# A change to a kernel

A Trainium2 kernel in Tile. Each change is traced through the code before it is run; then its result is given, and at the end why.

## The reference

~~~python
import numpy as np
import jax
import jax.numpy as jnp
def _softmax(x, axis=-1):
    return jax.nn.softmax(x, axis=axis)
def _gelu(x):
    return jax.nn.gelu(x, approximate=True)
def _silu(x):
    return jax.nn.silu(x)
def _sigmoid(x):
    return jax.nn.sigmoid(x)
def _layernorm(x, axis=-1, eps=1e-5):
    m = jnp.mean(x, axis=axis, keepdims=True)
    v = jnp.var(x, axis=axis, keepdims=True)
    return (x - m) / jnp.sqrt(v + eps)
def _scatter_add(tgt, idx, src, axis=0):
    return tgt.at[idx].add(src)
def _segment_sum(src, seg, n):
    return jax.ops.segment_sum(src, seg, n)
kernel_name = 'mk_adj_preln_d1_adj_1024_03d2e8'
def setup_inputs(seed: int = 0):
    np.random.seed(seed)
    _w = jnp.asarray
    def _rec_inputs():
        import jax
        import jax.numpy as jnp
        _gk = jax.random.key(seed)
        x = 7.22e-05 + 1 * jax.random.normal(jax.random.fold_in(_gk, 1), (3327, 1024), jnp.float32)
        _a = jax.random.bernoulli(jax.random.fold_in(_gk, 2), 0.00240457, (3327, 3327))
        _a = jnp.logical_or(_a, jnp.swapaxes(_a, -1, -2))
        _a = jnp.logical_or(_a, jnp.eye(3327, dtype=bool))
        adj = _a.astype(jnp.int32)
        return x, adj
    x, adj = _rec_inputs()
    def _L0_gnn_setup():
        import jax, jax.numpy as jnp
        import numpy as np
        N, D, O = (8192, 1024, 1024)
        key = jax.random.key(seed)
        ks = jax.random.split(key, 6)
        s = 1.0 / np.sqrt(D)
        x = jax.random.normal(ks[0], (N, D), dtype=jnp.float32)
        adj = jax.random.randint(ks[1], (N, N), 0, 2, dtype=jnp.int32)
        Wf = jax.random.normal(ks[2], (D, D), dtype=jnp.float32) * s
        Wg = jax.random.normal(ks[3], (D, D), dtype=jnp.float32) * s
        W = jax.random.normal(ks[4], (D, O), dtype=jnp.float32) * s
        bf = jnp.zeros((D,), dtype=jnp.float32)
        bg = jnp.zeros((D,), dtype=jnp.float32)
        bW = jnp.zeros((O,), dtype=jnp.float32)
        return {'x': x, 'adj': adj, 'Wf': Wf, 'bf': bf, 'Wg': Wg, 'bg': bg, 'W': W, 'bW': bW}
    _L0_gnn_all = _L0_gnn_setup()
    _L0_gnn_in = {k: v for k, v in _L0_gnn_all.items() if k in ('Wf', 'bf', 'Wg', 'bg', 'W', 'bW', )}
    del _L0_gnn_all
    return {
        "x": x,
        "adj": adj,
        "L0_gnn_Wf": _L0_gnn_in["Wf"],
        "L0_gnn_bf": _L0_gnn_in["bf"],
        "L0_gnn_Wg": _L0_gnn_in["Wg"],
        "L0_gnn_bg": _L0_gnn_in["bg"],
        "L0_gnn_W": _L0_gnn_in["W"],
        "L0_gnn_bW": _L0_gnn_in["bW"],
    }
def reference(x, adj, L0_gnn_Wf, L0_gnn_bf, L0_gnn_Wg, L0_gnn_bg, L0_gnn_W, L0_gnn_bW):
    import jax
    import jax.numpy as jnp
    def _L0_gnn_ref(x, adj, Wf, bf, Wg, bg, W, bW):
        import jax, jax.numpy as jnp
        import numpy as np
        N, D, O = (8192, 1024, 1024)
        NEG = jnp.float32(-9000000000000000.0)
        f = x @ Wf + bf
        g = x @ Wg + bg
        e = jax.nn.relu(f @ g.T)
        scores = jnp.where(adj > 0, e, NEG)
        attention = jax.nn.softmax(scores, axis=1)
        x_W = x @ W + bW
        return attention @ x_W
    h = jnp.maximum(_layernorm(x, axis=-1), 0.0)
    x = x + _L0_gnn_ref(h, adj, L0_gnn_Wf, L0_gnn_bf, L0_gnn_Wg, L0_gnn_bg, L0_gnn_W, L0_gnn_bW)
    return x
~~~

## The kernel

This version passes the check below.

~~~python
from contextlib import ExitStack
import concourse.bass as bass
import concourse.tile as tile
from concourse import mybir
from concourse.masks import make_identity, make_lower_triangular, make_upper_triangular
from concourse._compat import with_exitstack
FP = mybir.dt.float32
I32 = mybir.dt.int32
AF = mybir.ActivationFunctionType
ALU = mybir.AluOpType
AX = mybir.AxisListType
PSUM = bass.MemoryType.PSUM
DRAM = bass.MemoryType.DRAM
NEG = -9000000000000000.0
BIG = 3.0e38
EPS = 1e-5
BF = mybir.dt.bfloat16
SEG = 16
KM = 40
KL = 24
MORE = 2
NBIN = 48
CAPS = [37, 25, 23, 22, 21, 21, 20, 20, 19, 19, 18, 18, 17, 17, 17, 16, 16, 15, 15, 15, 14, 14, 13, 13, 12, 11]
ORDER = [24, *range(24), 25]
ONE_CHUNK = 16
AHEAD = 3
LAG = 4
@with_exitstack
def dense_path(
    ctx: ExitStack,
    tc: tile.TileContext,
    x: bass.AP,
    adj: bass.AP,
    Wf: bass.AP,
    bf: bass.AP,
    Wg: bass.AP,
    bg: bass.AP,
    W: bass.AP,
    bW: bass.AP,
    out: bass.AP,
):
    nc = tc.nc
    N, D = x.shape
    O = W.shape[1]
    P = 128
    CB = 512
    KD = D // P
    NT = (N + P - 1) // P
    NB = (N + CB - 1) // CB
    TPB = CB // P
    OH = O // CB
    R = 2
    def rows(t):
        return min(P, N - t * P)
    def cols(b):
        return min(CB, N - b * CB)
    const = ctx.enter_context(tc.tile_pool(name="const", bufs=1))
    big = ctx.enter_context(tc.tile_pool(name="big", bufs=1))
    dram = ctx.enter_context(tc.tile_pool(name="dram", bufs=1, space=DRAM))
    ident = const.tile([P, P], FP, name="ident")
    make_identity(nc, ident)
    eps = const.tile([P, 1], FP, name="eps")
    nc.gpsimd.memset(eps, EPS)
    bf_sb = const.tile([P, KD], FP, name="bf_sb")
    bg_sb = const.tile([P, KD], FP, name="bg_sb")
    T = [big.tile([P, KD, cols(b)], FP, name=f"T{b}") for b in range(NB)]
    xw_d = [dram.tile([rows(t), O], FP, name=f"xw_d{t}") for t in range(NT)]
    fT_d = [dram.tile([P, KD, rows(t)], FP, name=f"fT_d{t}") for t in range(NT)]
    with tc.tile_pool(name="weights", bufs=2) as wpool:
        def load_weight(w, name):
            w_sb = wpool.tile([P, KD, w.shape[1]], FP, tag="w", name=name)
            for k in range(KD):
                nc.gpsimd.dma_start(w_sb[:, k, :], w[k * P : (k + 1) * P, :])
            return w_sb
        with tc.tile_pool(name="ln", bufs=3) as ln, tc.tile_pool(name="lnc", bufs=1) as lnc, tc.tile_pool(
            name="p_tr", bufs=3, space=PSUM
        ) as p_tr, tc.tile_pool(name="p_xw", bufs=4, space=PSUM) as p_xw:
            bW_sb = lnc.tile([P, O], FP, name="bW_sb")
            def normed_T(t):
                n = rows(t)
                xt = ln.tile([P, D], FP, name="xt")
                nc.sync.dma_start(xt[:n], x[t * P : t * P + n, :])
                st = ln.tile([P, D // CB, 6], FP, name="st")
                for c in range(D // CB):
                    nc.vector.bn_stats(st[:n, c, :], xt[:n, c * CB : (c + 1) * CB])
                mv = ln.tile([P, 2], FP, name="mv")
                nc.vector.bn_aggr(mv[:n], st[:n])
                rstd = ln.tile([P, 1], FP, name="rstd")
                nc.scalar.activation(rstd[:n], mv[:n, 1:2], AF.Sqrt, bias=eps[:n])
                nc.vector.reciprocal(rstd[:n], rstd[:n])
                nc.vector.tensor_scalar(
                    xt[:n], xt[:n], mv[:n, 0:1], rstd[:n], op0=ALU.subtract, op1=ALU.mult
                )
                b, c0 = t // TPB, (t % TPB) * P
                for k0 in range(0, KD, 4):
                    ps = p_tr.tile([P, 4, P], FP, name="ps_tr")
                    for k in range(4):
                        nc.tensor.transpose(
                            ps[:, k, :n], xt[:n, (k0 + k) * P : (k0 + k + 1) * P], ident[:n, :n]
                        )
                    nc.scalar.activation(T[b][:, k0 : k0 + 4, c0 : c0 + n], ps[:, :, :n], AF.Relu)
            def xw_rows(t):
                n = rows(t)
                b, c0 = t // TPB, (t % TPB) * P
                xw = ln.tile([P, O], FP, name="xw")
                for o in range(OH):
                    ps = p_xw.tile([P, CB], FP, name="ps_xw")
                    for k in range(KD):
                        nc.tensor.matmul(
                            ps[:n],
                            T[b][:, k, c0 : c0 + n],
                            W_sb[:, k, o * CB : (o + 1) * CB],
                            start=(k == 0),
                            stop=(k == KD - 1),
                        )
                    nc.vector.tensor_add(
                        xw[:n, o * CB : (o + 1) * CB], ps[:n], bW_sb[:n, o * CB : (o + 1) * CB]
                    )
                nc.sync.dma_start(xw_d[t], xw[:n])
            W_sb = load_weight(W, "W_sb")
            nc.gpsimd.dma_start(bW_sb, bass.AP(tensor=bW.tensor, offset=bW.offset, ap=[[0, P], [1, O]]))
            nc.gpsimd.dma_start(bf_sb, bf.rearrange("(k p) -> p k", p=P))
            nc.gpsimd.dma_start(bg_sb, bg.rearrange("(k p) -> p k", p=P))
            Wf_sb = load_weight(Wf, "Wf_sb")
            normed_T(0)
            for t in range(NT):
                if t + 1 < NT:
                    normed_T(t + 1)
                xw_rows(t)
        with tc.tile_pool(name="stage", bufs=2) as stage, tc.tile_pool(
            name="p_fg", bufs=8, space=PSUM
        ) as p_fg:
            def project_T(b, w_sb, bias):
                n = cols(b)
                s = stage.tile([P, KD, CB], FP, name="s")
                for d in range(KD):
                    ps = p_fg.tile([P, CB], FP, name="ps_fg")
                    for k in range(KD):
                        nc.tensor.matmul(
                            ps[:, :n],
                            w_sb[:, k, d * P : (d + 1) * P],
                            T[b][:, k, :],
                            start=(k == 0),
                            stop=(k == KD - 1),
                        )
                    nc.scalar.activation(s[:, d, :n], ps[:, :n], AF.Identity, bias=bias[:, d : d + 1])
                return s
            for b in range(NB):
                s = project_T(b, Wf_sb, bf_sb)
                for t in range(b * TPB, min(NT, (b + 1) * TPB)):
                    c0 = (t % TPB) * P
                    nc.sync.dma_start(fT_d[t], s[:, :, c0 : c0 + rows(t)])
            Wg_sb = load_weight(Wg, "Wg_sb")
            for b in range(NB):
                s = project_T(b, Wg_sb, bg_sb)
                nc.vector.tensor_copy(T[b], s[:, :, : cols(b)])
    fpool = ctx.enter_context(tc.tile_pool(name="fT", bufs=2))
    spool = ctx.enter_context(tc.tile_pool(name="scores", bufs=2))
    ptpool = ctx.enter_context(tc.tile_pool(name="PT", bufs=1))
    apool = ctx.enter_context(tc.tile_pool(name="adj", bufs=3))
    mpool = ctx.enter_context(tc.tile_pool(name="limit", bufs=2))
    xwpool = ctx.enter_context(tc.tile_pool(name="xw", bufs=4))
    opool = ctx.enter_context(tc.tile_pool(name="res", bufs=2))
    small = ctx.enter_context(tc.tile_pool(name="small", bufs=4))
    p_s = ctx.enter_context(tc.tile_pool(name="p_s", bufs=2, space=PSUM))
    p_t = ctx.enter_context(tc.tile_pool(name="p_t", bufs=2, space=PSUM))
    p_o = ctx.enter_context(tc.tile_pool(name="p_o", bufs=1, space=PSUM))
    def attention(t):
        n = rows(t)
        fT = fpool.tile([P, KD, P], FP, name="fT")
        nc.sync.dma_start(fT[:, :, :n], fT_d[t])
        S = spool.tile([P, N], FP, name="S")
        mx = small.tile([P, NB], FP, name="mx")
        for b in range(NB):
            w = cols(b)
            a = apool.tile([P, CB], I32, name="a")
            nc.gpsimd.dma_start(a[:n, :w], adj[t * P : t * P + n, b * CB : b * CB + w])
            lim = mpool.tile([P, CB], FP, name="lim")
            nc.vector.tensor_scalar(lim[:n, :w], a[:n, :w], 0.0, BIG, op0=ALU.is_gt, op1=ALU.mult)
            nc.vector.tensor_scalar(lim[:n, :w], lim[:n, :w], NEG, None, op0=ALU.add)
            ps = p_s.tile([P, CB], FP, name="ps_s")
            for k in range(KD):
                nc.tensor.matmul(
                    ps[:n, :w], fT[:, k, :n], T[b][:, k, :], start=(k == 0), stop=(k == KD - 1)
                )
            sb = S[:n, b * CB : b * CB + w]
            nc.vector.scalar_tensor_tensor(sb, ps[:n, :w], 0.0, lim[:n, :w], op0=ALU.max, op1=ALU.min)
            nc.vector.tensor_reduce(mx[:n, b : b + 1], sb, AX.X, ALU.max)
        nmx = small.tile([P, 1], FP, name="nmx")
        nc.vector.tensor_reduce(nmx[:n], mx[:n], AX.X, ALU.max, negate=True)
        rs = small.tile([P, 1], FP, name="rs")
        nc.scalar.activation(S[:n], S[:n], AF.Exp, bias=nmx[:n], accum_out=rs[:n])
        nc.vector.reciprocal(rs[:n], rs[:n])
        return S, rs
    def transpose(t, S, PT):
        n = rows(t)
        c0 = (t % R) * P
        for g, j0 in enumerate(range(0, NT, 4)):
            js = range(j0, min(NT, j0 + 4))
            ps = p_t.tile([P, 4, P], FP, name="ps_t")
            for j in js:
                nc.tensor.transpose(
                    ps[: rows(j), j - j0, :n], S[:n, j * P : j * P + rows(j)], ident[:n, :n]
                )
            full = sum(rows(j) == P for j in js)
            for m, i0, i1 in ((P, 0, full), (rows(js[-1]), full, len(js))):
                if i1 > i0:
                    to, of = PT[:m, j0 + i0 : j0 + i1, c0 : c0 + n], ps[:m, i0:i1, :n]
                    if g % 2:
                        nc.scalar.copy(to, of)
                    else:
                        nc.vector.tensor_copy(to, of)
    def output(ts, PT, rss):
        acc = {
            (t, o): p_o.tile([P, CB], FP, name=f"acc{t % R}_{o}") for t in ts for o in range(OH)
        }
        for j in range(NT):
            m = rows(j)
            xw = xwpool.tile([P, O], FP, name="xw2")
            nc.sync.dma_start(xw[:m], xw_d[j])
            for t in ts:
                n = rows(t)
                c0 = (t % R) * P
                for o in range(OH):
                    nc.tensor.matmul(
                        acc[t, o][:n],
                        PT[:m, j, c0 : c0 + n],
                        xw[:m, o * CB : (o + 1) * CB],
                        start=(j == 0),
                        stop=(j == NT - 1),
                    )
        for t in ts:
            n = rows(t)
            r = opool.tile([P, O], FP, name="r")
            nc.gpsimd.dma_start(r[:n], x[t * P : t * P + n, :])
            for o in range(OH):
                ro = r[:n, o * CB : (o + 1) * CB]
                nc.vector.scalar_tensor_tensor(
                    ro, acc[t, o][:n], rss[t][:n], ro, op0=ALU.mult, op1=ALU.add
                )
            nc.gpsimd.dma_start(out[t * P : t * P + n, :], r[:n])
    S, rss = {}, {}
    PT = None
    for t in range(NT + 1):
        if t < NT:
            S[t], rss[t] = attention(t)
        if t:
            u = t - 1
            if u % R == 0:
                PT = ptpool.tile([P, NT, R * P], FP, name="PT")
            transpose(u, S[u], PT)
            if u % R == R - 1 or u == NT - 1:
                output(range(u - u % R, u + 1), PT, rss)
@with_exitstack
def edge_path(ctx: ExitStack, tc: tile.TileContext, x, adj, Wf, bf, Wg, bg, W, bW, out, flag):
    nc = tc.nc
    N, D = x.shape
    O = W.shape[1]
    P = 128
    CB = 512
    KD = D // P
    QB = 342
    QW = 3 * QB
    NT = (N + P - 1) // P
    OH = O // CB
    SW = -(-N // SEG)
    PW = KL + 1
    def rows(t):
        return min(P, N - t * P)
    def pieces(t):
        n = rows(t)
        m = n - n % 16
        return [(0, m), (m, n - m)] if 0 < m < n else [(0, n)]
    const = ctx.enter_context(tc.tile_pool(name="const", bufs=1))
    wts = ctx.enter_context(tc.tile_pool(name="wts", bufs=1))
    dram = ctx.enter_context(tc.tile_pool(name="dram", bufs=1, space=DRAM))
    hd = dram.tile([N, D], FP, name="hd")
    pd = dram.tile([N, PW], I32, name="pd")
    cd = dram.tile([N, SEG * 8], FP, name="cd")
    ident = const.tile([P, P], FP, name="ident")
    make_identity(nc, ident)
    iotak = const.tile([P, KM], FP, name="iotak")
    nc.gpsimd.iota(iotak, pattern=[[1, KM]], base=0, channel_multiplier=0, allow_small_or_imprecise_dtypes=True)
    bads = const.tile([P, 3], FP, name="bads")
    nc.gpsimd.memset(bads, 0.0)
    perm = const.tile([P, NT], I32, name="perm")
    final = const.tile([P, 1], I32, name="final")
    A_sb = wts.tile([P, KD, QW], FP, name="A_sb")
    vb = wts.tile([P, QW], FP, name="vb")
    with ExitStack() as part1:
        pool1 = lambda name, bufs, **kw: part1.enter_context(tc.tile_pool(name=name, bufs=bufs, **kw))
        c1 = pool1("c1", 1)
        wrow = pool1("wrow", 2)
        wT = pool1("wT", 2)
        ln = pool1("ln", 6)
        lnj = pool1("lnj", 1)
        kpool = pool1("key", 5)
        cpool = pool1("cand", 2)
        candp = pool1("candp", 4)
        p_tr = pool1("p_tr", 2, space=PSUM)
        p_mm = pool1("p_mm", 4, space=PSUM)
        p_c = pool1("p_c", 1, space=PSUM)
        eps = c1.tile([P, 1], FP, name="eps")
        nc.gpsimd.memset(eps, EPS)
        HW = SEG // 2 * SW
        iotaj = c1.tile([P, HW], FP, name="iotaj")
        nc.gpsimd.iota(iotaj, pattern=[[1, HW]], base=1, channel_multiplier=0, allow_small_or_imprecise_dtypes=True)
        iotap = c1.tile([P, P], FP, name="iotap")
        nc.gpsimd.iota(iotap, pattern=[[1, P]], base=0, channel_multiplier=0, allow_small_or_imprecise_dtypes=True)
        held = p_c.tile([P, NBIN + KL + SEG * 8], FP, name="held")
        iotad, lst, pos = held[:, :NBIN], held[:, NBIN : NBIN + KL], held[:, NBIN + KL :]
        nc.vector.tensor_copy(iotad, iotap[:, :NBIN])
        part = c1.tile([P, 1], FP, name="part_no")
        nc.gpsimd.iota(part, pattern=[[0, 1]], base=0, channel_multiplier=1, allow_small_or_imprecise_dtypes=True)
        tri = c1.tile([P, P], BF, name="tri")
        make_upper_triangular(nc, tri, val=1.0, diag=False)
        low = c1.tile([P, P], BF, name="low")
        make_lower_triangular(nc, low, val=1.0, diag=True)
        onesd = c1.tile([P, NBIN], FP, name="onesd")
        nc.gpsimd.memset(onesd, 1.0)
        pay = c1.tile([P, NT, PW], I32, name="pay")
        deg = pay.bitcast(FP)[:, :, KL]
        half = c1.tile([P, 1], FP, name="half")
        cnt = c1.tile([P, NT], FP, name="cnt")
        rp = c1.tile([P, NT], FP, name="rp")
        oh = c1.tile([P, NT, NBIN], BF, name="oh")
        nc.gpsimd.memset(deg, 1.0)
        nc.gpsimd.memset(cnt, 1.0)
        nc.gpsimd.memset(rp, float(P * 2 * NT))
        nc.gpsimd.memset(oh[:, NT - 1, :], 0.0)
        pre = p_c.tile([P, NBIN], FP, name="pre")
        rs, xs, stats, cands = {}, {}, {}, {}
        def load(t):
            n = rows(t)
            r = rs[t] = kpool.tile([P, N], FP, name="r")
            xt = xs[t] = ln.tile([P, D], FP, name="xt")
            for b, m in pieces(t):
                nc.sync.dma_start(r.bitcast(I32)[b : b + m], adj[t * P + b : t * P + b + m, :])
            for b, m in pieces(t):
                nc.sync.dma_start(xt[b : b + m], x[t * P + b : t * P + b + m, :])
        def degrees(t):
            n, r = rows(t), rs[t]
            a = r.bitcast(I32)
            for i, (b, e) in enumerate([(0, HW), (HW, N)] if t >= NT - 2 else [(0, N)]):
                to = deg[:n, t : t + 1] if not i else half[:n]
                nc.scalar.activation(r[:n, b:e], a[:n, b:e], AF.Sign, accum_out=to)
                if i:
                    nc.scalar.activation(deg[:n, t : t + 1], deg[:n, t : t + 1], AF.Identity, bias=half[:n])
        def keys(t):
            n, r = rows(t), rs[t]
            for b, e in ((0, HW), (HW, N)):
                nc.gpsimd.tensor_mul(r[:n, b:e], r[:n, b:e], iotaj[:n, : e - b])
        def measured(t):
            n, xt = rows(t), xs[t]
            stats[t] = ln.tile([P, 1], FP, name="nmr"), ln.tile([P, 1], FP, name="rstd")
            if t % 2:
                st = lnj.tile([P, D // CB, 6], FP, name="st")
                for c in range(D // CB):
                    nc.vector.bn_stats(st[:n, c, :], xt[:n, c * CB : (c + 1) * CB])
                xs[t, 0] = mv = ln.tile([P, 2], FP, name="mv")
                nc.vector.bn_aggr(mv[:n], st[:n])
        def rooted(t):
            n, xt = rows(t), xs[t]
            nmr, rstd = stats[t]
            if t % 2:
                mv = xs[t, 0]
                nc.scalar.activation(nmr[:n], mv[:n, 0:1], AF.Copy, scale=-1.0)
                nc.scalar.activation(rstd[:n], mv[:n, 1:2], AF.Sqrt, bias=eps[:n])
            else:
                sums = lnj.tile([P, 2], FP, name="sums")
                j = lnj.tile([P, D], BF, name="lnj")
                nc.scalar.activation(j[:n], xt[:n], AF.Copy, accum_out=sums[:n, 0:1])
                nc.scalar.activation(nmr[:n], sums[:n, 0:1], AF.Copy, scale=-1.0 / D)
                j = lnj.tile([P, D], BF, name="lnj")
                nc.scalar.activation(j[:n], xt[:n], AF.Square, bias=nmr[:n], accum_out=sums[:n, 1:2])
                nc.scalar.activation(rstd[:n], sums[:n, 1:2], AF.Sqrt, bias=eps[:n], scale=1.0 / D)
        def inverted(t):
            rstd = stats[t][1]
            nc.vector.reciprocal(rstd[: rows(t)], rstd[: rows(t)])
        def scaled(t):
            n, xt = rows(t), xs[t]
            nmr, rstd = stats[t]
            nc.scalar.activation(nmr[:n], nmr[:n], AF.Copy, scale=rstd[:n])
            nc.scalar.activation(xt[:n], xt[:n], AF.Relu, bias=nmr[:n], scale=rstd[:n])
            for b, m in pieces(t):
                nc.scalar.dma_start(hd[t * P + b : t * P + b + m, :], xt[b : b + m])
        def left(t):
            for b, m in pieces(t):
                nc.scalar.dma_start(cd[t * P + b : t * P + b + m, :], cands[t][b : b + m])
        def edges(t):
            n, r = rows(t), rs[t]
            cand = cands[t] = candp.tile([P, SEG * 8], FP, name="cand")
            for s in range(SEG):
                nc.vector.max(cand[:n, s * 8 : s * 8 + 8], r[:n, s * SW : min(N, (s + 1) * SW)])
            nc.vector.tensor_scalar(
                pos[:n], cand[:n], 0.0, None, op0=ALU.is_gt, op1=ALU.add, accum_out=cnt[:n, t : t + 1]
            )
            upper = slice(SEG // 2 * 8, None)
            nc.vector.scalar_tensor_tensor(
                cand[:n, upper], pos[:n, upper], float(HW), cand[:n, upper], op0=ALU.mult, op1=ALU.add
            )
            for i in range(0, KL, 8):
                nc.vector.max(lst[:n, i : i + 8], cand[:n])
                if i + 8 < KL:
                    nc.vector.match_replace(cand[:n], lst[:n, i : i + 8], cand[:n], 0.0)
            nc.vector.tensor_scalar(pay[:n, t, :KL], lst[:n], 1.0, -1.0, op0=ALU.max, op1=ALU.add)
            nc.vector.tensor_scalar(oh[:n, t, :], iotad[:n], deg[:n, t : t + 1], None, op0=ALU.is_equal)
        def counted(t):
            n = rows(t)
            nc.tensor.matmul(pre, tri, oh[:, t, :], start=(t == 0), stop=False, skip_group_check=True)
            hit = cpool.tile([P, NBIN], FP, name="hit")
            nc.vector.scalar_tensor_tensor(
                hit[:n], pre[:n], 1.0, oh[:n, t, :], op0=ALU.mult, op1=ALU.mult, accum_out=rp[:n, t : t + 1]
            )
            nc.tensor.matmul(pre, low, oh[:, t, :], start=False, stop=(t == NT - 1), skip_group_check=True)
        def store_lists(t0, t1):
            full = min(t1, N // P)
            if full > t0:
                nc.scalar.dma_start(
                    pd[t0 * P : full * P, :].rearrange("(t p) k -> p t k", p=P), pay[:, t0:full, :]
                )
            if t1 > full:
                for b, m in pieces(full):
                    nc.scalar.dma_start(pd[full * P + b : full * P + b + m, :], pay[b : b + m, full, :])
        WgT = c1.tile([P, KD, QW], FP, name="WgT")
        bfT = c1.tile([P, KD], FP, name="bfT")
        bgT = c1.tile([P, KD], FP, name="bgT")
        nc.gpsimd.memset(WgT[:, :, D:], 0.0)
        nc.gpsimd.dma_start(bfT, bf.rearrange("(k p) -> p k", p=P))
        nc.gpsimd.dma_start(bgT, bg.rearrange("(k p) -> p k", p=P))
        nc.gpsimd.tensor_copy(WgT[:, :, D], bgT)
        emptied = []
        def empty(which):
            for e in [e for e in emptied if which(e)]:
                emptied.remove(e)
                e[2]()
        def transposed(t, to, wr):
            for g in range(0, KD, 4):
                ps = p_tr.tile([P, 4, P], FP, name="ps_tr")
                for k in range(4):
                    nc.tensor.transpose(ps[:, k, :], wr[:, (g + k) * P : (g + k + 1) * P], ident)
                emptied.append((t, to, lambda g=g, ps=ps: nc.scalar.copy(to[:, g : g + 4, :], ps)))
        def making_A():
            WfTs = {}
            def load_Wf(t, c):
                WfTs[c] = WfT = wT.tile([P, KD, P], FP, name="WfT")
                if c == KD:
                    nc.scalar.copy(WfT, bfT[:, :, None].to_broadcast([P, KD, P]))
                    return
                wr = wrow.tile([P, D], FP, name="wr")
                nc.sync.dma_start(wr, Wf[c * P : (c + 1) * P, :])
                transposed(t, WfT, wr)
            def product(t, c, o):
                empty(lambda e: e[1] is WfTs[c])
                ps = p_mm.tile([P, CB], FP, name="ps_A")
                for k in range(KD):
                    nc.tensor.matmul(
                        ps[:, :QB], WfTs[c][:, k, :], WgT[:, k, o : o + QB], start=(k == 0), stop=(k == KD - 1)
                    )
                to = A_sb[:, c, o : o + QB] if c < KD else vb[:, o : o + QB]
                emptied.append((t + 1, ps, lambda: nc.scalar.copy(to, ps[:, :QB])))
            load_Wf((yield), 0)
            for c in range(KD + 1):
                product((yield), c, 0)
                product((yield), c, QB)
                if c < KD:
                    load_Wf((yield), c + 1)
                product((yield), c, 2 * QB)
        making, steps = making_A(), 0
        next(making)
        NSTEP, T0, T1 = 4 * (KD + 1), KD // 2, NT - 1
        for i in range(NT + 3):
            empty(lambda e: e[0] < i)
            if i < NT:
                load(i)
                if i < T0:
                    for c in (2 * i, 2 * i + 1):
                        wr = wrow.tile([P, D], FP, name="wr")
                        nc.sync.dma_start(wr, Wg[c * P : (c + 1) * P, :])
                        transposed(i, WgT[:, :, c * P : (c + 1) * P], wr)
                degrees(i)
                keys(i)
                measured(i)
            late = NT - 2
            if i - 3 < late and i >= 3:
                scaled(i - 3)
            if i >= NT:
                for t in range(late, NT) if i == NT else ():
                    inverted(t)
                    scaled(t)
            if i < NT and (i % 2 == 0 or i >= late):
                rooted(i)
            if i and (i - 1) % 2 and i - 1 < late:
                rooted(i - 1)
            if i and i <= NT:
                edges(i - 1)
                if i - 1 < late:
                    inverted(i - 1)
            if i >= 3:
                left(i - 3)
            if i > LAG and i <= NT:
                counted(i - 1 - LAG)
            if i >= 7 and i % 4 == 3:
                store_lists(i - 7, i - 3)
            while T0 <= i < T1 and steps * (T1 - T0) < NSTEP * (i + 1 - T0):
                try:
                    making.send(i)
                except StopIteration:
                    pass
                steps += 1
        for t in range(NT - LAG, NT):
            counted(t)
        store_lists(24, NT)
        caps = c1.tile([P, NT], FP, name="caps")
        for i, cap in enumerate(CAPS):
            nc.gpsimd.memset(caps[:, i : i + 1], float(cap))
        incl = c1.tile([P, NBIN], FP, name="incl")
        nc.vector.tensor_tensor_scan(incl, onesd, pre, 0.0, op0=ALU.mult, op1=ALU.add)
        nc.vector.tensor_scalar(incl, incl, -1.0, float(N), op0=ALU.mult, op1=ALU.add)
        above = kpool.tile([P, N], FP, name="r")[:, : NT * NBIN].rearrange("p (t d) -> p t d", d=NBIN)
        nc.vector.tensor_mul(above, oh, incl[:, None, :].to_broadcast([P, NT, NBIN]))
        rank = c1.tile([P, NT], FP, name="rank")
        nc.vector.tensor_reduce(rank, above, AX.X, ALU.add)
        ranki = c1.tile([P, NT], I32, name="ranki")
        nc.vector.tensor_add(ranki, rank, rp)
        lo = c1.tile([P, NT], I32, name="lo")
        nc.vector.tensor_scalar(lo, ranki, P - 1, None, op0=ALU.bitwise_and)
        hi = c1.tile([P, NT], I32, name="hi")
        nc.vector.tensor_scalar(hi, ranki, 7, None, op0=ALU.logical_shift_right)
        ohp = kpool.tile([P, N], FP, name="r").bitcast(BF)[:, : NT * P].rearrange("p (t d) -> p t d", d=P)
        nc.vector.tensor_tensor(
            ohp, lo[:, :, None].to_broadcast([P, NT, P]), iotap[:, None, :].to_broadcast([P, NT, P]), op=ALU.is_equal
        )
        ohs = c1.tile([P, NT, NT], BF, name="ohs")
        nc.vector.tensor_tensor(
            ohs, hi[:, :, None].to_broadcast([P, NT, NT]), iotap[:, None, :NT].to_broadcast([P, NT, NT]), op=ALU.is_equal
        )
        place = c1.tile([P, NT, 2, NT], BF, name="place")
        nc.vector.tensor_tensor(
            place[:, :, 0, :], ohs, iotap[:, :NT, None].to_broadcast([P, NT, NT]), op=ALU.mult
        )
        nc.vector.tensor_scalar(place[:, :, 1, :], ohs, part, None, op0=ALU.mult)
        ps = p_mm.tile([P, CB], FP, name="ps_A")
        for t in range(NT):
            nc.tensor.matmul(
                ps[:, : 2 * NT], ohp[:, t, :], place[:, t, :, :].rearrange("p a s -> p (a s)"),
                start=(t == 0), stop=(t == NT - 1),
            )
        tens = c1.tile([P, NT], FP, name="tens")
        nc.vector.tensor_copy(tens, ps[:, NT : 2 * NT])
        nc.vector.scalar_tensor_tensor(tens, ps[:, :NT], float(P), tens, op0=ALU.mult, op1=ALU.add)
        nc.vector.tensor_scalar(perm, tens, float(N - 1), None, op0=ALU.min)
        over = c1.tile([P, 1], FP, name="over")
        nc.vector.tensor_scalar(over, part, float(rows(NT - 1)), float(N), op0=ALU.is_ge, op1=ALU.mult)
        nc.vector.tensor_tensor(final, perm[:, NT - 1 : NT], over, op=ALU.add)
        ne = c1.tile([P, NT], FP, name="ne")
        nc.vector.tensor_tensor(ne, deg, cnt, op=ALU.not_equal)
        nc.vector.tensor_reduce(bads[:, 0:1], ne, AX.X, ALU.max)
        nc.vector.tensor_scalar(ne, deg, 1.0, None, op0=ALU.is_lt)
        nc.vector.tensor_reduce(bads[:, 1:2], ne, AX.X, ALU.max)
        slots = c1.tile([P, NT, NT], BF, name="slots")
        nc.vector.tensor_tensor(slots, ohs, caps[:, None, :].to_broadcast([P, NT, NT]), op=ALU.mult)
        has = c1.tile([P, NT], FP, name="has")
        nc.vector.tensor_reduce(has, slots, AX.X, ALU.add)
        nc.vector.scalar_tensor_tensor(ne, has, 1.0, deg, op0=ALU.max, op1=ALU.is_lt)
        nc.vector.tensor_reduce(bads[:, 2:3], ne, AX.X, ALU.max)
    W_sb = ctx.enter_context(tc.tile_pool(name="W", bufs=1)).tile([P, KD, O], FP, name="W_sb")
    nc.sync.dma_start(W_sb, W.rearrange("(k p) o -> p k o", p=P))
    bWb = ctx.enter_context(tc.tile_pool(name="bW", bufs=1)).tile([P, O], FP, name="bWb")
    nc.sync.dma_start(bWb, bW[None, :].to_broadcast([P, O]))
    psp = ctx.enter_context(tc.tile_pool(name="ps", bufs=2))
    gpool = ctx.enter_context(tc.tile_pool(name="G", bufs=25))
    mpool = ctx.enter_context(tc.tile_pool(name="more", bufs=1))
    hpool = ctx.enter_context(tc.tile_pool(name="hp", bufs=1))
    qpool = ctx.enter_context(tc.tile_pool(name="q", bufs=2))
    hTpool = ctx.enter_context(tc.tile_pool(name="hT", bufs=1))
    yTpool = ctx.enter_context(tc.tile_pool(name="yT", bufs=1))
    xpool = ctx.enter_context(tc.tile_pool(name="xp", bufs=2))
    jpool = ctx.enter_context(tc.tile_pool(name="junk", bufs=1))
    small = ctx.enter_context(tc.tile_pool(name="small", bufs=2))
    p_q = ctx.enter_context(tc.tile_pool(name="p_q", bufs=2, space=PSUM))
    p_t = ctx.enter_context(tc.tile_pool(name="p_t", bufs=2, space=PSUM))
    p_y = ctx.enter_context(tc.tile_pool(name="p_y", bufs=1, space=PSUM))
    p_o = ctx.enter_context(tc.tile_pool(name="p_o", bufs=2, space=PSUM))
    def gather(to, table, idx, **kw):
        return nc.gpsimd.indirect_dma_start(
            out=to,
            out_offset=None,
            in_=table,
            in_offset=bass.IndirectOffsetOnAxis(ap=idx, axis=0),
            **kw,
        )
    def transposed2(to, of):
        for g in range(0, KD, 4):
            ps = p_t.tile([P, 4, P], FP, name="ps_t")
            for k in range(4):
                nc.tensor.transpose(ps[:, k, :], of[:, (g + k) * P : (g + k + 1) * P], ident)
            nc.scalar.copy(to[:, g : g + 4, :], ps)
    st = {}
    banks = {}
    def filled(pool, name, row, w, at):
        ps = pool.tile([P, CB], FP, name=name)
        if at < 2:
            nc.tensor.matmul(ps, ident, A_sb[:, 0, :CB], start=True, stop=True)
        o = at * w % row.shape[1]
        nc.scalar.copy(ps[:, :w], row[:, o : o + w])
        banks[name, at] = ps
    for at in range(2):
        filled(p_q, "ps_q", vb, QB, at)
        filled(p_o, "ps_o", bWb, CB, at)
    def prepare(s):
        e = st[s] = {}
        pi = psp.tile([P, PW], I32, name="pi")
        gather(pi, pd[:, :], perm[:, s : s + 1])
        hp = gpool.tile([P, D], FP, name="G") if s == ORDER[1] else hpool.tile([P, D], FP, name="hp")
        gather(hp, hd[:, :], perm[:, s : s + 1])
        hT = hTpool.tile([P, KD, P], FP, name="hT")
        transposed2(hT, hp)
        q = e["q"] = qpool.tile([P, QW], FP, name="q")
        for i, o in enumerate(range(0, QW, QB)):
            at = 3 * ORDER.index(s) + i
            ps = banks.pop(("ps_q", at))
            for k in range(KD):
                nc.tensor.matmul(
                    ps[:, :QB], hT[:, k, :], A_sb[:, k, o : o + QB], start=False, stop=(k == KD - 1),
                    skip_group_check=True,
                )
            nc.scalar.copy(q[:, o : o + QB], ps[:, :QB])
            if at + 2 < 3 * NT:
                filled(p_q, "ps_q", vb, QB, at + 2)
        df = pi.bitcast(FP)[:, KL : KL + 1]
        mask = e["mask"] = small.tile([P, KM], FP, name="mask")
        nc.vector.tensor_scalar(mask, iotak, df, NEG, op0=ALU.is_ge, op1=ALU.mult)
        e["sc"] = small.tile([P, KM], FP, name="sc")
        if s == NT - 1:
            e["x"] = gpool.tile([P, O], FP, name="G")
            gather(e["x"], x[:, :], perm[:, s : s + 1])
        e["edges"] = [pi[:, k : k + 1] for k in range(KL)]
        if s >= MORE:
            return
        ct = xpool.tile([P, O], FP, name="res")[:, : SEG * 8]
        gather(ct, cd[:, :], perm[:, s : s + 1])
        found = mpool.tile([P, KM - KL + 8], FP, name="found")
        for i in range(0, KM - KL + 8, 8):
            nc.vector.max(found[:, i : i + 8], ct)
            if i < KM - KL:
                nc.vector.match_replace(ct, found[:, i : i + 8], ct, 0.0)
        more = mpool.tile([P, KM - KL], I32, name="more")
        nc.vector.tensor_scalar(more, found[:, 8:], 1.0, -1.0, op0=ALU.max, op1=ALU.add)
        e["edges"] += [more[:, k : k + 1] for k in range(KM - KL)]
    G = {}
    def dot(s, k):
        e = st[s]
        g = G[s, k] = gpool.tile([P, D], FP, name="G")
        st["gathered"] = gather(g, hd[:, :], e["edges"][k])
        junk = jpool.tile([P, D], BF, name="junk")
        nc.vector.tensor_tensor_reduce(
            junk, g, e["q"][:, :D], 1.0, e["q"][:, D : D + 1], op0=ALU.mult, op1=ALU.add,
            accum_out=e["sc"][:, k : k + 1],
        )
    def dots_of_first(s, cap):
        e = st[s]
        for k in range(cap):
            G[s, k] = gpool.tile([P, D], FP, name="G")
            st["gathered"] = gather(G[s, k], hd[:, :], e["edges"][k])
        sums = mpool.tile([P, 3, cap], FP, name="sums")
        for i, o in enumerate(range(0, D, QB)):
            w = min(QB, D - o)
            for k in range(cap):
                junk = jpool.tile([P, D], BF, name="junk")
                nc.vector.tensor_tensor_reduce(
                    junk[:, :w], G[s, k][:, o : o + w], e["q"][:, o : o + w], 1.0,
                    e["q"][:, D : D + 1] if o + w == D else 0.0, op0=ALU.mult, op1=ALU.add,
                    accum_out=sums[:, i, k : k + 1],
                )
        nc.vector.tensor_reduce(e["sc"][:, :cap], sums.rearrange("p c k -> p k c"), AX.X, ALU.add)
    def softmax(s, k0, k1, last):
        e = st[s]
        sc = e["sc"][:, k0:k1]
        nc.vector.scalar_tensor_tensor(sc, sc, 0.0, e["mask"][:, k0:k1], op0=ALU.max, op1=ALU.add)
        nm = small.tile([P, 1], FP, name="nm")
        nc.vector.tensor_reduce(nm, sc, AX.X, ALU.max, negate=True)
        if k0:
            nc.vector.tensor_tensor(nm, nm, e["nm"], op=ALU.min)
        l = small.tile([P, 1], FP, name="l")
        nc.scalar.activation(sc, sc, AF.Exp, bias=nm, accum_out=l)
        if k0:
            al = small.tile([P, 1], FP, name="al")
            nc.scalar.activation(al, e["nm"], AF.Exp, bias=nm, scale=-1.0)
            nc.vector.scalar_tensor_tensor(l, e["l"], al, l, op0=ALU.mult, op1=ALU.add)
        if last:
            rs = small.tile([P, 1], FP, name="rs")
            nc.vector.reciprocal(rs, l)
            if k0:
                nc.vector.tensor_tensor(al, al, rs, op=ALU.mult)
            nc.vector.tensor_scalar(sc, sc, rs, None, op0=ALU.mult)
        if k0:
            nc.scalar.activation(e["y"], e["y"], AF.Copy, scale=al)
        e["nm"], e["l"] = nm, l
    def on_tensor(s, k0, k1):
        m = min(max(0, CAPS[s] - 12), k1 - k0 - 2) if s != ORDER[0] else (k1 - k0) // 2
        ks = range(max(k0, 1), k1)
        return [k for i, k in enumerate(ks) if (i + 1) * m // len(ks) > i * m // len(ks)]
    def sum_transposed(e, g, first, last):
        if first:
            e["yT"] = p_y.tile([P, KD, P], FP, name="yT_ps")
        for c in range(KD):
            nc.tensor.matmul(
                e["yT"][:, c, :], g[:, c * P : (c + 1) * P], ident, is_transpose=True,
                start=(first and c % 4 == 0), stop=(last and c % 4 == 3), skip_group_check=True,
            )
    def combine(s, k0, k1, last):
        e = st[s]
        if not k0:
            e["y"] = G[s, 0]
        y = e["y"]
        e["first"] = True
        pe = on_tensor(s, k0, k1) if last else []
        for k in range(k0, k1):
            p = e["sc"][:, k : k + 1]
            g = G[s, k]
            if k in pe:
                nc.scalar.activation(g, g, AF.Copy, scale=p)
                sum_transposed(e, g, e["first"], False)
                e["first"] = False
            elif k == 0:
                nc.scalar.activation(y, y, AF.Copy, scale=p)
            else:
                nc.vector.scalar_tensor_tensor(y, g, p, y, op0=ALU.mult, op1=ALU.add)
    def project(s):
        e = st[s]
        yT = yTpool.tile([P, KD, P], FP, name="yT")
        sum_transposed(e, e["y"], e["first"], True)
        for g in range(0, KD, 4):
            nc.scalar.copy(yT[:, g : g + 4, :], e["yT"][:, g : g + 4, :])
        r = e["r"] = xpool.tile([P, O], FP, name="res")
        for o in range(OH):
            at = OH * ORDER.index(s) + o
            ps = banks.pop(("ps_o", at))
            for k in range(KD):
                nc.tensor.matmul(
                    ps, yT[:, k, :], W_sb[:, k, o * CB : (o + 1) * CB], start=False, stop=(k == KD - 1),
                    skip_group_check=True,
                )
            if s == NT - 1:
                nc.vector.tensor_tensor(
                    r[:, o * CB : (o + 1) * CB], ps, e["x"][:, o * CB : (o + 1) * CB], op=ALU.add
                )
                continue
            nc.scalar.copy(r[:, o * CB : (o + 1) * CB], ps)
            if at + 2 < OH * NT:
                filled(p_o, "ps_o", bWb, CB, at + 2)
        if s < NT - 1:
            gather(r, x[:, :], perm[:, s : s + 1], compute_op=ALU.add)
    def finish(s):
        with tc.issue_after(st["gathered"].ins):
            ins = nc.gpsimd.indirect_dma_start(
                out=out[:, :],
                out_offset=bass.IndirectOffsetOnAxis(ap=perm[:, s : s + 1] if s < N // P else final, axis=0),
                in_=st[s]["r"],
                in_offset=None,
                bounds_check=None if s < N // P else N - 1,
                oob_is_err=s < N // P,
            )
        tc.declare_no_dep(ins.ins, group="results", reason="other rows")
        tc.add_to_no_dep_group("results", ins.ins)
    def failed():
        worst = small.tile([P, 1], FP, name="bad")
        nc.vector.tensor_reduce(worst, bads, AX.X, ALU.max)
        onesf = small.tile([P, 1], FP, name="onesf")
        nc.vector.memset(onesf, 1.0)
        ps = p_t.tile([P, 4, P], FP, name="ps_t")[:, 0, :]
        nc.tensor.matmul(ps[0:1, 0:1], worst, onesf, start=True, stop=True)
        nc.vector.tensor_copy(flag[0:1, 0:1], ps[0:1, 0:1])
        return nc.values_load(flag[0:1, 0:1], min_val=0, max_val=1 << 20)
    units = []
    for s in ORDER:
        cap = CAPS[s]
        half = (cap + 1) // 2
        units += [(s, 0, half), (s, half, cap)] if cap > ONE_CHUNK else [(s, 0, cap)]
    done = set()
    def dots(s, ks):
        for k in ks:
            if (s, k) not in done:
                done.add((s, k))
                dot(s, k)
    prepare(ORDER[0])
    prepare(ORDER[1])
    dots_of_first(ORDER[0], CAPS[ORDER[0]])
    done.update((ORDER[0], k) for k in range(CAPS[ORDER[0]]))
    for i, (s, k0, k1) in enumerate(units):
        last = k1 == CAPS[s]
        at = ORDER.index(s)
        dots(s, range(k0, k1))
        softmax(s, k0, k1, last)
        if i + 1 < len(units):
            s2, a, b = units[i + 1]
            dots(s2, range(a, min(b, a + AHEAD)))
        if last and at:
            finish(ORDER[at - 1])
        combine(s, k0, k1, last)
        if last:
            project(s)
            if at + 2 < NT:
                prepare(ORDER[at + 2])
            if at + 2 == NT - 1:
                bad = failed()
    finish(ORDER[-1])
    return bad
def kernel_body(tc: tile.TileContext, x, adj, Wf, bf, Wg, bg, W, bW, out):
    nc = tc.nc
    with tc.tile_pool(name="flag", bufs=1) as fpool:
        flag = fpool.tile([1, 1], I32, name="flag")
        bad = edge_path(tc, x, adj, Wf, bf, Wg, bg, W, bW, out, flag)
        with tc.If(bad > 0):
            dense_path(tc, x, adj, Wf, bf, Wg, bg, W, bW, out)
_INS = [
    "x", "adj", "L0_gnn_Wf", "L0_gnn_bf", "L0_gnn_Wg", "L0_gnn_bg", "L0_gnn_W", "L0_gnn_bW",
]
def kernel(**inputs):
    import numpy as _np
    import concourse.bacc as _bacc
    import concourse.tile as _tile
    from concourse import mybir as _mybir
    from concourse.bass_utils import run_bass_kernel_spmd as _run
    nc = _bacc.Bacc("TRN2", target_bir_lowering=False, num_devices=1)
    arrays, args = {}, []
    for name in _INS:
        a = _np.ascontiguousarray(inputs[name])
        arrays[f"in_{name}_dram"] = a
        args.append(nc.dram_tensor(f"in_{name}_dram", a.shape, _mybir.dt.from_np(a.dtype), kind="ExternalInput").ap())
    x = arrays["in_x_dram"]
    args.append(nc.dram_tensor("out_0_dram", x.shape, _mybir.dt.from_np(x.dtype), kind="ExternalOutput").ap())
    with _tile.TileContext(nc) as tc:
        kernel_body(tc, *args)
    r = _run(nc, [arrays], core_ids=[0])
    return r.results[0]["out_0_dram"]
~~~

## The check

Each version is built for the chip and then run in the instruction-level simulator with its race detector on. The run must end, and the outputs must be finite and agree with the reference within bounds. A version can fail by a data race, a semaphore race, a deadlock, NaN or inf, wrong values, a read of memory that it has not written, or a refusal by the build. The simulator fills memory that was never written with NaN and refuses most reads of bytes that still belong to an earlier tile. Tile gives a tile its slot at its first write; tiles of one tag take their slots in the order in which the code first writes them, while other ready work may be reordered; a deadlock over slots is found when the kernel is built.

## Change 1, to the kernel above

~~~diff
--- before.py
+++ after.py
@@ -468,16 +468,15 @@
                 product((yield), c, 2 * QB)
         making, steps = making_A(), 0
         next(making)
-        NSTEP, T0, T1 = 4 * (KD + 1), KD // 2, NT - 1
+        NSTEP, T0, T1 = 4 * (KD + 1), KD, NT + 2
         for i in range(NT + 3):
             empty(lambda e: e[0] < i)
             if i < NT:
                 load(i)
-                if i < T0:
-                    for c in (2 * i, 2 * i + 1):
-                        wr = wrow.tile([P, D], FP, name="wr")
-                        nc.sync.dma_start(wr, Wg[c * P : (c + 1) * P, :])
-                        transposed(i, WgT[:, :, c * P : (c + 1) * P], wr)
+                if i < KD:
+                    wr = wrow.tile([P, D], FP, name="wr")
+                    nc.sync.dma_start(wr, Wg[i * P : (i + 1) * P, :])
+                    transposed(i, WgT[:, :, i * P : (i + 1) * P], wr)
                 degrees(i)
                 keys(i)
                 measured(i)
@@ -511,6 +510,7 @@
         for t in range(NT - LAG, NT):
             counted(t)
         store_lists(24, NT)
+        empty(lambda e: True)
         caps = c1.tile([P, NT], FP, name="caps")
         for i, cap in enumerate(CAPS):
             nc.gpsimd.memset(caps[:, i : i + 1], float(cap))
~~~

### Trace

1. The hunks in order.
 - Constants: `T0` goes from KD//2 = 4 to 8, `T1` from NT-1 = 26 to NT+2 = 29 (N = 3327, NT = 26 since 26·128 = 3328, so the old T1 was 25).
 - Wg load: one `wr` row block per trip for i = 0..7 instead of two for i = 0..3. It touches tags `wr` (2 slots), `ps_tr` (2 slots), `WgT`.
 - New `empty(lambda e: True)` after `store_lists(24, NT)`: it touches the `emptied` list, `ps_A`, `vb`.

2. Correction to step 1: with NT = 26, old T1 = 25 and new T1 = 28. The loop runs i = 0..28. NSTEP = 4·9 = 36.

3. Are all 36 steps sent? The while condition is `T0 <= i < T1 and steps*20 < 36*(i+1-8)`. At i = 8: steps·20 < 36, so steps 0 and 1, giving 2. At i = 27: 36·20 = 720, steps reaches 36. Generator yields: one first `load_Wf`, then 9·3 products and 8 later loads: 1+27+8 = 36. `next(making)` stops at the first yield; the 36th send runs the last product and raises StopIteration, which is caught. So the last product is issued at i = 27, and the trip at 28 still exists.

4. Are the last evictions drained? A product at t = 27 appends t+1 = 28; `empty(e[0] < i)` at i = 28 takes only entries below 28. Those entries remain after the loop. The new `empty(lambda e: True)` flushes them before `ps_A` is allocated again for the rank matmul. So `vb[:, 2*QB:]` is written before `filled(p_q, ..., vb, ...)` reads it.

5. Is WgT complete before the first product? Wg block 7 is transposed at i = 7, with entries (7, ...). `empty(e[0] < 8)` at the top of i = 8 emits both copies. The first product comes at the end of i = 8, so its reads of `WgT[:, k, 0:342]` follow in program order and Tile draws the RAW edge. Column D comes from `bgT` by `tensor_copy`, columns beyond from the memset.

6. `ps_tr` slots, 2 in the pool. Wg trips: each trip makes two tiles, emptied at the top of the next trip, before the next two are written. In the old code four per trip were made with only two slots, and the evictions were all deferred to the next trip. Would that old order have deadlocked? The third tile's first write needs a release from a copy traced later on ACT. PE waiting for a copy that needs only earlier transposes is satisfiable, provided ACT instructions between do not need PE; the new order is less demanding.

7. `ps_tr` in the making phase: `load_Wf` appends (t, WfT) twice. The next send is `product`, whose `empty(e[1] is WfTs[c])` drains it when c is that block. Sequence per c: product(c,0), product(c,QB), load(c+1), product(c,2QB), then product(c+1,0) drains c+1. Two loads are separated by three products, the first draining the earlier load. At most two undrained `ps_tr`, equal to the slots.

8. `ps_A` slots, 4. Products per trip: steps rate 1.8, so at most 2 sends per trip. Entries with t+1 = i+1 are emptied when e[0] < i', that is at i+2. Outstanding at the send of trip i: those from trip i-1 (up to 2) and i (up to 2), so at most 4. The older rate was 36/21 = 1.71 per trip, also 2 at most. The fifth tile comes after a top-of-trip drain. PSUM banks are unchanged at 2+4+held and pre.

9. `wT` slots, 2: WfTs[c+1] is written while c is still used by product(c,2QB). WfT(c+2) is written after c's products are traced. Its write is the copy, traced after them; at c = KD a scalar copy writes directly. Fine.

10. `wr` tag: Wg i = 7 then Wf 0 at i = 8 reuse two slots, with releases by transposes that have already been traced.

11. ACT order near the tail: trips 26 and 27 put products on PE after `counted(i-1-LAG)` calls, and their copies on ACT. `counted` at the tail (t = 22..25) is on PE after products 27. Does a product wait on anything behind `counted`? Its operands are WfT and WgT, emitted earlier. Product (8, ...) uses WfT(8), a plain ACT copy. The `counted` PSUM group `pre` sits in a different bank from `ps_A`, since tiles are padded to banks. At i = 28 ACT does `left(25)`, a DMA on `cands[25]`, independent of PE.

12. The last `ps_A` in the rank step: three or four earlier tiles are all drained by the flush, so a slot is free. The flush's copies are executed late but before part1 closes, so `A_sb` and `vb` outlive the pool `c1` and `p_mm` as they sit in `wts`. The closure in `product` binds `to` and `ps` per call, so each lambda holds its own tile.

13. Weighing: no fault follows. The riskiest access is the read of `vb[:, 684:1026]` and `A_sb` tails, closed by `empty(lambda e: True)` ahead of `caps`. Values are unchanged, as only order moves. Forecast is a pass.

Verdict before the run: it passes the check (chance of passing: 91 in 100).

### Result

The version passed the check. It also gave the right result on a Trainium2 chip.

## Why change 1 passed

A near version read memory that it had not written, or went out of bounds:

~~~text
RuntimeError: Attempt to read data for sbuf tensor vb_82 (id: 13) accessed memory that's uninitialized
~~~

From that version to this one:

~~~diff
--- before.py
+++ after.py
@@ -511,4 +511,5 @@
             counted(t)
         store_lists(24, NT)
+        empty(lambda e: True)
         caps = c1.tile([P, NT], FP, name="caps")
         for i, cap in enumerate(CAPS):
~~~

The place most likely to break is the last deferred copy. `product` only queues its eviction, `emptied.append((t + 1, ps, ...))`, and the loop drains with `empty(lambda e: e[0] < i)`.

With `T0` = 8 and `T1` = 28, 35 of the 36 steps are sent by the end of trip 26. The 36th is sent at trip 27: the product of `c` = 8 (`KD`) at `2 * QB`, whose copy goes to `vb[:, 684:1026]` and is tagged 28. The last trip is `i` = 28, and 28 < 28 is false, so the loop never emits that copy. `empty(lambda e: True)` after `store_lists(24, NT)` does, before `filled` reads that third of `vb` for the first time, at `at` = 2 inside `prepare`.

The near version differs only by that line, and its message names `vb_82` as uninitialized. The copy was never in the program, so the tail of `vb` had no writer; the message does not print the columns, but by the code `vb[:, 684:1026]` is the only part of `vb` without a writer.

In the kernel before the change `T1` was 25. The last product was sent at trip 24 with tag 25, and the drain at trip 26 emitted it.

The deciding rule comes from the code: every queued eviction needs a drain after it. The message confirms it.

The trace in hindsight. The forecast was right. Step 4 decided it: entries tagged 28 outlive the loop and the new flush emits them before `vb` is read. The near version's run settles that the flush is needed.

Step 7, "the first draining the earlier load": it is the second; the first of the three, `product(c, 2 * QB)`, drains only `WfTs[c]`.

Step 11, "Trips 26 and 27 put products on PE after `counted(i-1-LAG)`": `counted` needs `i <= NT`, so trip 27 has none.

Step 12, "three or four earlier tiles are all drained by the flush": one entry remains.

Step 13 lists "`A_sb` tails" as closed by the flush; the last `A_sb` product is step 33 of 36, drained inside the loop.

Step 1's `T1` values were corrected in step 2, to 25 and 28.

To carry over. When a change moves the last producer of a deferred-work list towards the end of a loop, compare the tag of its last entry with the drain condition of the last trip, and look for a flush before the first reader.
